# A change to a kernel

A Trainium2 kernel in raw Bass. Each change is traced through the code before it is run; then its result is given, and at the end why.

## The inputs

The reference program's inputs, by name, type and shape:

~~~text
L0_attn_x: float32 [1, 2048, 128]
L0_attn_ln_g: float32 [128]
L0_attn_ln_b: float32 [128]
L0_attn_w1_w: float32 [128, 128]
L0_attn_w1_b: float32 [128]
L0_attn_v1_w: float32 [128, 128]
L0_attn_v1_b: float32 [128]
L0_attn_w2_w: float32 [128, 128]
L0_attn_w2_b: float32 [128]
L0_attn_conv_w: float32 [128, 1, 3]
L0_attn_A_log: float32 [128, 16]
L0_attn_D_skip: float32 [128]
L0_attn_W_dt: float32 [128, 128]
L0_attn_b_dt: float32 [128]
L0_attn_W_B: float32 [128, 16]
L0_attn_W_C: float32 [128, 16]
L0_ffn_Wr: float32 [128, 8]
L0_ffn_br: float32 [8]
L0_ffn_W1: float32 [8, 128, 512]
L0_ffn_b1: float32 [8, 512]
L0_ffn_W2: float32 [8, 512, 128]
L0_ffn_b2: float32 [8, 128]
L0_c: float32 [1, 128]
L0_wmod: float32 [128, 768]
L1_attn_Wq: float32 [128, 128]
L1_attn_bq: float32 [128]
L1_attn_Wk: float32 [128, 128]
L1_attn_bk: float32 [128]
L1_attn_Wv: float32 [128, 128]
L1_attn_bv: float32 [128]
L1_attn_Wo: float32 [128, 128]
L1_attn_bo: float32 [128]
L1_ffn_router_w: float32 [8, 128]
L1_ffn_w1: float32 [8, 128, 512]
L1_ffn_w2: float32 [8, 512, 128]
L1_c: float32 [1, 128]
L1_wmod: float32 [128, 768]
~~~

## The kernel

This version passes the check below. Parts that the changes do not touch are left out, as marked.

~~~python
from contextlib import ExitStack
import numpy as np
import concourse.bass as bass
from concourse import mybir
F32 = mybir.dt.float32
BF16 = mybir.dt.bfloat16
ALU = mybir.AluOpType
ACT = mybir.ActivationFunctionType
AX = mybir.AxisListType
D = 128
L = 2048
C = 512
NC = L // C
TILES = L // 128
TPC = C // 128
HALF = L // 2
NS = 16
UNS = 4
EPS = 1e-5
COLS = ["ln_g", "ln_b", "w1_b", "v1_b", "w2_b", "b_dt", "D_skip", "conv0", "conv1", "conv2",
        "c0", "c1", "bq", "bk", "bo", "part1", "part2"]
COL = {n: i for i, n in enumerate(COLS)}
A_LOG = len(COLS)
NCOLS = A_LOG + NS
MATS = ["mean", "ident", "w1", "v1", "w2", "W_dt", "W_BC", "WqT", "WkT", "WvT", "WoT", "group", "rotate", "bv_rows"]
FIRST_MATS = 4
MAT = {n: i for i, n in enumerate(MATS)}
SA, CA, GA, SB, CB, GB = range(6)
NE = 8
HC = 4
CAP = 308
REP = 128 // NE
EARLY = 2
ROUND_MMS = 5
ROUNDS = 8
I32 = mybir.dt.int32
NH = 16
HD = D // NH
UN = 4
KT = TILES
SCALE = float(HD) ** -0.5
THETA = 10000.0
TWO_MINUS_ONES = float(np.array([0xBF80BF80], np.uint32).view(np.float32)[0])
SHIFT = 2
GROUP = 3 * HD
VM = 32
SPAN = L // HD
STORES = NC + 1
STACK_LOADS = 5
def maxima_stream():
    found = []
    for step in range(KT):
        found += [(step, "scores", (step, c)) for c in range(NC)]
        if step and step % 4 == 0:
            found.append((step, "row", step // 4 - 1))
    found.append((KT, "row", KT // 4 - 1))
    return found
STREAM = maxima_stream()
SN = len(STREAM)
RING = 3
assert SN % RING == 2
SCORES = KT * NC
ROWS = KT // 4
AHEAD = 2
def build(nc, xT_in, cols_in, mats_in, wmod_in, bcsel_in, router_in, digits_in, cos_in, sin_in, zero_in, spread_in, moe_in, out):
    with ExitStack() as ctx:
        def sb(name, shape, dt=F32):
            return ctx.enter_context(nc.sbuf_tensor(name, shape, dt))
        def phase():
            inner = ExitStack()
            return inner, lambda name, shape, dt=F32: inner.enter_context(nc.sbuf_tensor(name, shape, dt))
        def sem(name):
            return ctx.enter_context(nc.semaphore(name))
        psum = ctx.enter_context(nc.psum_tensor("psum", [128, 8, C], F32))
        def banks(b, n):
            return psum[:, b:b + n, :].rearrange("p b c -> p (b c)")
# ... lines 77 to 91 left out
        ln_xc = sb("ln_xc", [128, L])
# ... lines 93 to 96 left out
        def col(name):
            return cols[:, COL[name]:COL[name] + 1]
        def mat(name):
            return mats[:, MAT[name], :]
        def modc(layer, j):
            return mod[:, 6 * layer + j:6 * layer + j + 1]
# ... lines 103 to 119 left out
        gates_dram = [nc.dram_tensor(f"gates_dram{n}", (NE, L), F32).ap() for n in range(2)]
        ident_b = sb("ident_b", [128, 128], BF16)
        tile_max = sb("tile_max", [128, KT, NC])
        row_max = sb("row_max", [128, 4, 4])
        max_parts = sb("max_parts", [128, 4, 4, SHIFT], BF16)
# ... lines 125 to 164 left out
        attn_scope, attn_sb = phase()
# ... lines 166 to 169 left out
        attn_scope, attn_sb = phase()
        probs = attn_sb("probs", [128, 4, L])
        qk_parts = [attn_sb(n, [128, 3, L], BF16) for n in ("q_parts", "k_parts")]
# ... lines 173 to 175 left out
        q_stack = attn_sb("q_stack", [128, UN, L], BF16)
        k_stack = attn_sb("k_stack", [128, UN, L], BF16)
        v_all = attn_sb("v_all", [128, KT, NH, HD + 1])
# ... lines 179 to 181 left out
        parts_dram = [nc.dram_tensor(n, (128, 3, L), BF16).ap() for n in ("q_dram", "k_dram")]
        o_dram = nc.dram_tensor("o_dram", (128, NC, C), F32).ap()
        sums_dram = nc.dram_tensor("sums_dram", (NH, NC, C), F32).ap()
# ... lines 185 to 204 left out
        ln_xn_ready = sem("ln_xn_ready")
# ... lines 206 to 250 left out
        parts_stored = sem("parts_stored")
        stack_step, stacks_clear = sem("stack_step"), sem("stacks_clear")
        stack_in = [sem(f"stack_in{u}") for u in range(UN)]
        av_ps, v_pad, v_all_ready, v_head_ready = sem("av_ps"), sem("v_pad"), sem("v_all_ready"), sem("v_head_ready")
        s1_ps, s1_read, row_copied, max_step, max_parts_ready = (sem(n) for n in ("s1_ps", "s1_read", "row_copied", "max_step", "max_parts_ready"))
        s2_ps, p_ready, pv_done, o_copied = (sem(n) for n in ("s2_ps", "p_ready", "pv_done", "o_copied"))
# ... lines 257 to 273 left out
        def c_bank(hf, k):
            return 2 if k == 0 else (6, 4)[hf]
        def chunk(t, c):
            return t[:, c * C:(c + 1) * C]
        def half(t, hf):
            return t[:, hf * HALF:(hf + 1) * HALF]
        @block.sync
        def _(sp):
            sp.dma_start(cols[:], cols_in).then_inc(params_in, 16)
            sp.dma_start(mats[:, :FIRST_MATS], mats_in[:, :FIRST_MATS]).then_inc(params_in, 16)
            sp.dma_start(bcsel_f[:], bcsel_in).then_inc(params_in, 16)
            for c in range(NC):
                sp.dma_start(chunk(xT, c), chunk(xT_in, c)).then_inc(x_in[c], 16)
# ... lines 287 to 300 left out
                def gates(e, k):
                    sp.dma_start(gate_bc[:, k, :], gates_dram[layer][bass.ds(e, 1)].rearrange("o t -> (o t)").partition_broadcast(128)).then_inc(m["gates_in"][k], 16)
# ... lines 303 to 326 left out
            def attention():
                sp.wait_ge(ln_in_ready, 3 * NC)
                sp.dma_start(cosT[:], cos_in).then_inc(tables_in, 16)
                sp.dma_start(sinT[:], sin_in).then_inc(tables_in, 16)
                sp.dma_start(spread_sums[:], spread_in).then_inc(tables_in, 16)
                for hf in range(2):
                    sp.wait_ge(lo_ready, 4 * hf + 4)
                    sp.wait_ge(mid_ready, 4 * hf + 4)
                    for j in range(2):
                        at = slice(hf * HALF, (hf + 1) * HALF)
                        sp.dma_start(parts_dram[j][:, :, at], qk_parts[j][:, :, at]).then_inc(parts_stored, 16)
                sp.wait_ge(parts_stored, 64)
                sp.wait_ge(stacks_clear, 1)
                def stack(h, u):
                    rows = bass.ds(h * HD, HD)
                    q, k = q_stack[:, u, :], k_stack[:, u, :]
                    sp.dma_start(q[0:SHIFT].bitcast(F32), zero_in).then_inc(stack_in[u], 16)
                    q_rows = parts_dram[0][rows].rearrange("i b t -> (i b) t").unsqueeze(0).to_broadcast([3, GROUP, L])
                    sp.dma_start(q[SHIFT:SHIFT + 3 * GROUP], q_rows).then_inc(stack_in[u], 16)
                    for a in range(3):
                        lo = SHIFT + a * GROUP
                        k_rows = parts_dram[1][rows, a, :].unsqueeze(1).to_broadcast([HD, 3, L])
                        sp.dma_start(k[lo:lo + GROUP], k_rows).then_inc(stack_in[u], 16)
                def store(u, sums_at, o_at):
                    sp.dma_start(sums_at, o_sb[HD:128:32, u % 2, :]).then_inc(o_stored[u % 2], 16)
                    for j in range(NC):
                        sp.dma_start(o_at(j), o_sb[32 * j:32 * j + HD, u % 2, :]).then_inc(o_stored[u % 2], 16)
                for u in range(UN):
                    stack(u, u)
                with sp.Fori(0, NH // UN - 1) as i:
                    for u in range(UN):
                        h = i * UN + u
                        sp.wait_ge(o_copied, h + 2)
                        store(u, sums_dram[bass.ds(h, 1)].rearrange("o j t -> (o j) t"), lambda j: o_dram[bass.ds(h * HD, HD), j, :])
                        sp.wait_ge(s2_ps, h * 2 * KT + 2 * KT)
                        stack(h + UN, u)
                for u in range(UN):
                    h = NH - UN + u
                    sp.wait_ge(o_copied, h + 2)
                    if u == 0:
                        for k in range(2):
                            sp.wait_ge(o_stored[k], 16 * STORES * (1 + h // 2))
                        sp.dma_start(sums[0:h * HD, :], sums_dram[0:h].rearrange("h j t -> (h j t)").rearrange("(p t) -> p t", t=SPAN)).then_inc(o_in, 16)
                        sp.dma_start(attnT[0:h * HD, :], o_dram[0:h * HD].rearrange("r j t -> r (j t)")).then_inc(o_in, 16)
                    at = slice(h * HD, (h + 1) * HD)
                    store(u, sums[at, :], lambda j: attnT[at, j * C:(j + 1) * C])
# ... lines 373 to 380 left out
        def _(pe):
# ... lines 382 to 418 left out
            def ssm_inputs():
                for c in range(NC):
                    pe.wait_ge(normed_ready, c + 1)
                    mm(psum[:, c, :], mat("w1"), chunk(normT, c), start=True, stop=True).then_inc(x1_ps, 1)
                    mm(psum[:, 4 + c, :], mat("v1"), chunk(normT, c), start=True, stop=True).then_inc(v_ps, 1)
                pe.wait_ge(mats_loaded, 16)
                for c in range(NC):
                    pe.wait_ge(x1_ready, c + 1)
                    pe.wait_ge(v_ready, c + 1)
                    pe.wait_ge(u_ready, c + 1)
                    mm(psum[:, c, :], mat("W_dt"), chunk(uT, c), start=True, stop=True).then_inc(dt_ps, 1)
                    mm(psum[:, 4 + c, :], mat("W_BC"), chunk(uT, c), start=True, stop=True).then_inc(bc_ps, 1)
# ... lines 431 to 437 left out
                def spread_b(hf, n, column):
                    pe.wait_ge(b_copied, n)
                    spread(0, hf, column, b_bc_ready)
                def spread_c(hf, n, k, column):
                    pe.wait_ge(g_ready, n + 1)
                    spread(c_bank(hf, k), hf, column + NS, c_bc_ready)
# ... lines 444 to 579 left out
            def attention():
# ... lines 581 to 584 left out
                def ring(hs, p):
                    before, heads_back = (p - RING, 0) if p >= RING else ((SN - 2, SN - 1, SN - 3)[p], 1)
                    _, kind, x = STREAM[before]
                    if kind == "row":
                        pe.wait_ge(row_copied, hs * ROWS + (x + 1 + ROWS * (1 - heads_back)))
                    else:
                        qt, c = x
                        pe.wait_ge(s1_read, hs * SCORES + (qt * NC + c + 1 + RING - SCORES * heads_back))
                    return psum[:, 4 + p % RING, :]
                def maxima(hs, u, p, turn=0):
                    step, kind, x = STREAM[p]
                    if p == 0:
                        pe.wait_ge(stack_in[u], turn * (16 * STACK_LOADS) + 16 * STACK_LOADS)
                    bank = ring(hs, p)
                    if kind == "scores":
                        qt, c = x
                        i = mm(bank, q_stack[:, u, qt * 128:(qt + 1) * 128], k_stack[:, u, c * C:(c + 1) * C], start=True, stop=True)
                    else:
                        pe.wait_ge(max_parts_ready, hs * 4 + (x + 1))
                        for j in range(4):
                            i = mm(bank[0:SHIFT, j * 128:(j + 1) * 128], max_parts[:, x, j, :], ident_b[:], start=True, stop=True)
                    i.then_inc(s1_ps, 1)
                def scores(h, u, t):
                    if t == 0:
                        pe.wait_ge(row_copied, h * ROWS + 2 * ROWS)
                    pe.wait_ge(p_ready, h * 2 * KT + (t + 1))
                    kt, b = t // 2, t % 2
                    for j in range(2):
                        at = b * HALF + j * C
                        i = mm(psum[:, 2 * b + j, :], k_stack[:, u, kt * 128:(kt + 1) * 128], q_stack[:, u, at:at + C], start=True, stop=True)
                    i.then_inc(s2_ps, 1)
                def values(h, u, kt):
                    if kt == 0:
                        pe.wait_ge(v_head_ready, h + 1)
                        pe.wait_ge(o_copied, h + 1)
                    pe.wait_ge(p_ready, h * 2 * KT + (2 * kt + 4))
                    for j in range(NC):
                        i = mm(psum[32 * j:32 * j + VM, 7, :], v_head[:, u, kt, :], probs[:, kt % 4, j * C:(j + 1) * C],
                               start=kt == 0, stop=kt == KT - 1)
                    i.then_inc(pv_done, 1)
                def head(h, u, turn, following=NH):
                    for kt in range(KT):
                        s = kt + AHEAD
                        mine = [(1, p) for p in range(SN) if STREAM[p][0] == s]
                        if s >= KT:
                            mine += [(2, p) for p in range(SN) if STREAM[p][0] == s - KT]
                        mine = [(d, p) for d, p in mine if d <= following]
                        def take(n):
                            for d, p in mine[:n]:
                                maxima(h + d, (u + d) % UN, p, turn + (u + d) // UN)
                            del mine[:n]
                        late = s == KT
                        scores(h, u, 2 * kt)
                        take(0 if late else 1)
                        scores(h, u, 2 * kt + 1)
                        take(0 if late else 1)
                        if kt:
                            values(h, u, kt - 1)
                        take(len(mine))
                    values(h, u, KT - 1)
                for p in range(SN):
                    maxima(0, 0, p)
                for p in range(SN):
                    if STREAM[p][0] < AHEAD:
                        maxima(1, 1, p)
# ... lines 650 to 654 left out
            def attention_out():
                pe.wait_ge(inv_ready, 1)
                pe.wait_ge(p_ready, 2 + 2 * KT * NH)
                for i in range(HD):
                    j = mm(banks(0, 4)[:, i * SPAN:(i + 1) * SPAN], spread_sums[:, i, :], sums[:], start=True, stop=True)
                    if (i + 1) * SPAN % C == 0:
                        j.then_inc(inv_ps, 1)
                pe.wait_ge(o_copied, 1 + NH)
                for c in range(NC):
                    pe.wait_ge(attn_ready, c + 1)
                    mm(psum[:, 4 + c, :], mat("WoT"), chunk(attnT, c), start=True, stop=True).then_inc(wo_ps, 1)
# ... lines 666 to 681 left out
        def _(act):
# ... lines 683 to 733 left out
            def ssm_scan():
                act.wait_ge(negA_ready, 1)
                for hf in range(2):
                    act.wait_ge(dt_ready, hf + 1)
                    with act.Fori(0, NS // UNS) as i:
                        for k in range(UNS):
                            n = i * UNS + (hf * NS + k)
                            act.wait_ge(b_bc_ready, n + 1)
                            act.wait_ge(dBu_ready, n + 1)
                            f(ssm_b[:, k % 2, :], banks(0, 2), ACT.Identity).then_inc(b_copied, 1)
                            act.wait_ge(scan_done, n + 1)
                            f(ssm_dA[:, k % 2, :], half(dtT, hf), ACT.Exp,
                              scale=negA[:, bass.ds(i * UNS + k, 1)]).then_inc(dA_ready, 1)
# ... lines 747 to 754 left out
            def route(layer):
                m = ms[layer]
                act.wait_ge(m["route_step"], 3)
                f(rt["prob"][:], rt["logit"][:], ACT.Exp).then_inc(m["exp_ready"], 1)
# ... lines 759 to 810 left out
            def attention():
                act.sem_inc(p_ready, 2)
                act.sem_inc(o_copied, 1)
                for k in range(2):
                    act.sem_inc(o_stored[k], 16 * STORES)
                def row(hs, u, p):
                    act.wait_ge(s1_ps, hs * SN + (p + 1))
                    x = STREAM[p][2]
                    f(q_stack[0:SHIFT, u, x * C:(x + 1) * C], psum[0:SHIFT, 4 + p % RING, :], ACT.Identity).then_inc(row_copied, 1)
                def head(h, u, turn, following=True):
                    for t in range(2 * KT):
                        kt, b = t // 2, t % 2
                        act.wait_ge(s2_ps, h * 2 * KT + (t + 1))
                        if b == 0:
                            act.wait_ge(pv_done, h * KT + (kt + 1))
                        f(probs[:, kt % 4, b * HALF:(b + 1) * HALF], banks(2 * b, 2), ACT.Exp, scale=SCALE).then_inc(p_ready, 1)
                        for p in range(SN):
                            at = 2 * (STREAM[p][0] - AHEAD) + (1 if STREAM[p][0] == KT else 2)
                            if following and STREAM[p][1] == "row" and t == at:
                                row(h + 1, (u + 1) % UN, p)
                    act.wait_ge(pv_done, h * KT + (KT + 4))
                    act.wait_ge(o_stored[u % 2], turn * (16 * STORES * UN // 2) + 16 * STORES * (u // 2 + 1))
                    f(o_sb[:, u % 2, :], psum[:, 7, :], ACT.Identity).then_inc(o_copied, 1)
                act.sem_inc(row_copied, ROWS)
                for p in range(SN):
                    if STREAM[p][1] == "row":
                        row(0, 0, p)
                with act.Fori(0, NH // UN - 1) as i:
                    for u in range(UN):
                        head(i * UN + u, u, i)
                for u in range(UN):
                    head(NH - UN + u, u, NH // UN - 1, following=u < UN - 1)
            def attention_out():
                for c in range(NC):
                    act.wait_ge(wo_ps, c + 1)
                    if c >= 2:
                        act.wait_ge(ln_in_ready, 3 * NC + c - 1)
                    f(proj_o[:, c % 2, :], psum[:, 4 + c, :], ACT.Identity, bias=gated_bo[:],
                      scale=modc(1, GA)).then_inc(wo_o_ready, 1)
# ... lines 850 to 865 left out
        def _(pool):
            g = nc.gpsimd
            def ssm_inputs():
                for hf in range(2):
                    pool.wait_ge(bc_r1_ready, hf + 1)
                    g.tensor_copy(half(bc_p2, hf), half(bc_r1, hf)).then_inc(bc_p2_ready, 1)
            def ssm_scan():
                for hf in range(2):
                    pool.wait_ge(dtu_ready, hf + 1)
                    with pool.Fori(0, NS // UNS) as i:
                        for k in range(UNS):
                            n = i * UNS + (hf * NS + k)
                            pool.wait_ge(b_copied, n + 1)
                            pool.wait_ge(scan_done, n + 1)
                            g.tensor_tensor(ssm_dBu[:, k % 2, :], half(dtuT, hf), ssm_b[:, k % 2, :], ALU.mult).then_inc(dBu_ready, 1)
            def experts(layer):
                m = ms[layer]
                def add(n, tb, gated_sem, value):
                    pool.wait_ge(gated_sem, value)
                    pool.wait_ge(m["acc_done"], n + 2)
                    g.tensor_tensor(chunk(moe_acc, tb), chunk(moe_acc, tb), gated[:, tb % 2, :],
                                    ALU.add).then_inc(m["acc_done"], 1)
                if layer == 0:
                    pool.sem_inc(m["acc_done"], 2 + NC)
                    for n in range(NC, EARLY * NC):
                        add(n, n % NC, early_gated, n + 1)
                else:
                    pool.sem_inc(m["acc_done"], 1)
                    pool.wait_ge(ln_in_ready, 2 * NC * (layer + 1))
                    g.memset(moe_acc[:], 0.0).then_inc(m["acc_done"], 1)
                with pool.Fori(0 if layer else 1, NE // 2) as i:
                    for k in range(2):
                        for tb in range(NC):
                            n = i * 2 * NC + (k * NC + tb)
                            add(n, tb, m["out_gated"], n + 3)
            def attention_inputs():
                pool.wait_ge(ln_in_ready, 3 * NC)
                pool.wait_ge(tables_in, 48)
                for m in range(2 * NC):
                    c, j = m // 2, m % 2
                    pool.wait_ge(qk_raw, m + 1)
                    if m >= 2:
                        pool.wait_ge(roped, m - 1)
                    g.tensor_tensor(rope_cos[:, m % 2, :], chunk(qkT[j], c), chunk(cosT, c), ALU.mult).then_inc(cos_ready, 1)
                for t in (q_stack, k_stack):
                    g.memset(t[:].bitcast(F32), 0.0).then_inc(stack_step, 1)
                pool.wait_ge(stack_step, 2)
                g.memset(k_stack[0:SHIFT].bitcast(F32), TWO_MINUS_ONES).then_inc(stacks_clear, 1)
                g.memset(v_head[:], 0.0).then_inc(v_pad, 1)
                g.memset(v_all[:, :, :, HD:HD + 1], 1.0).then_inc(v_pad, 1)
            def attention():
                pool.wait_ge(v_pad, 2)
                pool.wait_ge(v_all_ready, TILES)
                def head(h, u):
                    g.tensor_copy(v_head[:, u, :, 0:HD + 1], v_all[:, :, bass.ds(h, 1), :].rearrange("p k o d -> p k (o d)")).then_inc(v_head_ready, 1)
                for u in range(UN):
                    head(u, u)
                with pool.Fori(1, NH // UN) as i:
                    for u in range(UN):
                        pool.wait_ge(pv_done, i * (UN * KT) + (KT * (u - UN + 1) + 4))
                        head(i * UN + u, u)
            ssm_inputs()
# ... lines 928 to 933 left out
        def _(dve):
# ... lines 935 to 1060 left out
                def wide(t):
                    return t[:].unsqueeze(2).to_broadcast([128, TILES, NE])
                def each(t):
                    return t.unsqueeze(1).to_broadcast([128, TILES, NE])
# ... lines 1065 to 1106 left out
                    v.tensor_scalar(thr["add"][:], psum[:, 6, 0:1], -1.0, digit_size[:, at], ALU.add, ALU.mult).then_inc(m["thr_step"], 1)
# ... lines 1108 to 1155 left out
            def attention_inputs():
# ... lines 1157 to 1164 left out
                def rest(m):
                    c, j = m // 2, m % 2
                    if m >= 2:
                        dve.wait_ge(lo_ready, m - 1)
                    dve.wait_ge(hi_ready, m + 1)
                    dve.wait_ge(roped, m + 1)
                    v.tensor_tensor(qk_rest[:, m % 2, :], chunk(qkT[j], c), chunk(qk_parts[j][:, 0, :], c), ALU.subtract).then_inc(rest_ready, 1)
                def low(m):
                    c, j = m // 2, m % 2
                    dve.wait_ge(mid_ready, m + 1)
                    dve.wait_ge(rest_ready, m + 1)
                    v.tensor_tensor(chunk(qk_parts[j][:, 2, :], c), qk_rest[:, m % 2, :], chunk(qk_parts[j][:, 1, :], c), ALU.subtract).then_inc(lo_ready, 1)
# ... lines 1177 to 1183 left out
                dve.wait_ge(v_pad, 2)
                dve.wait_ge(mats_loaded, 16)
                bv = mat("bv_rows").rearrange("p (h d) -> p h d", h=NH)
                for t in range(TILES):
                    dve.wait_ge(av_ps, TPC * (t // TPC) + TPC)
                    src = psum[:, t // TPC, (t % TPC) * 128:(t % TPC + 1) * 128].rearrange("p (h d) -> p h d", h=NH)
                    v.tensor_tensor(v_all[:, t, :, 0:HD], src, bv, ALU.add).then_inc(v_all_ready, 1)
            def attention():
                dve.sem_inc(s1_read, RING)
                def head(hs, u):
                    for p in range(SN):
                        step, kind, x = STREAM[p]
                        if kind == "row":
                            continue
                        qt, c = x
                        dve.wait_ge(s1_ps, hs * SN + (p + 1))
                        v.tensor_reduce(tile_max[:, qt, c:c + 1], psum[:, 4 + p % RING, :], AX.X, ALU.max).then_inc(s1_read, 1)
                        if qt % 4 == 3 and c == NC - 1:
                            g = qt // 4
                            dve.wait_ge(s1_read, hs * SCORES + ((qt + 1) * NC + RING))
                            v.tensor_reduce(row_max[:, g, :], tile_max[:, 4 * g:4 * g + 4, :], AX.X, ALU.max).then_inc(max_step, 1)
                            dve.wait_ge(max_step, hs * 8 + (2 * g + 1))
                            v.tensor_copy(max_parts[:, g, :, 0], row_max[:, g, :]).then_inc(max_step, 1)
                            dve.wait_ge(max_step, hs * 8 + (2 * g + 2))
                            v.tensor_tensor(max_parts[:, g, :, 1], row_max[:, g, :], max_parts[:, g, :, 0], ALU.subtract).then_inc(max_parts_ready, 1)
                with dve.Fori(0, NH // UN) as i:
                    for u in range(UN):
                        head(i * UN + u, u)
                dve.wait_ge(o_in, 32)
                for k in range(2):
                    dve.wait_ge(o_stored[k], 16 * STORES * (1 + NH // 2))
                v.reciprocal(sums[:], sums[:]).then_inc(inv_ready, 1)
                for c in range(NC):
                    dve.wait_ge(inv_ps, c + 1)
                    v.tensor_tensor(chunk(attnT, c), chunk(attnT, c), psum[:, c, :], ALU.mult).then_inc(attn_ready, 1)
# ... lines 1219 to 1235 left out
def kernel(**inputs):
# ... lines 1237 to 1245 left out
    angles = np.tile(np.repeat(np.arange(L, dtype=np.float32)[:, None] * inv_freq[None, :], 2, axis=1), (1, NH)).T
# ... lines 1247 to 1274 left out
    arrays = {"xT_in": g["L0_attn_x"][0].T, "cols_in": cols, "mats_in": mats, "wmod_in": wmod, "bcsel_in": bcsel,
              "router_in": router, "digits_in": digit.astype(np.int32),
              "cos_in": np.cos(angles), "sin_in": np.sin(angles), "zero_in": np.zeros((SHIFT, L // 2), np.float32),
# ... lines 1278 to 1287 left out
    ins = {k: nc.dram_tensor(k, a.shape, mybir.dt.from_np(a.dtype), kind="ExternalInput").ap() for k, a in arrays.items()}
    moe_in = [[ins.pop(n) for n in e] for e in expert_arrays]
    out = nc.dram_tensor("outT", (128, L), F32, kind="ExternalOutput").ap()
# ... lines 1291 to 1294 left out
~~~

## The check

Each version is built for the chip and then run in the instruction-level simulator with its race detector on. The run must end, and the outputs must be finite and agree with the reference within bounds. A version can fail by a data race, a semaphore race, a deadlock, NaN or inf, wrong values, a read of memory that it has not written, or a refusal by the build. The simulator fills memory that was never written with NaN and refuses most reads of bytes that still belong to an earlier tile.

## Change 1, to the kernel above

~~~diff
--- before.py
+++ after.py
@@ -42,27 +42,31 @@
 THETA = 10000.0
 TWO_MINUS_ONES = float(np.array([0xBF80BF80], np.uint32).view(np.float32)[0])
 SHIFT = 2
-GROUP = 3 * HD
 VM = 32
 SPAN = L // HD
 STORES = NC + 1
-STACK_LOADS = 5
-def maxima_stream():
-    found = []
-    for step in range(KT):
-        found += [(step, "scores", (step, c)) for c in range(NC)]
-        if step and step % 4 == 0:
-            found.append((step, "row", step // 4 - 1))
-    found.append((KT, "row", KT // 4 - 1))
-    return found
-STREAM = maxima_stream()
-SN = len(STREAM)
+PAIRED = 3 * HD
+MAIN = 2 * PAIRED + 2 * HD
+EXT = 64
+STACK_LOADS = 14
+def maxima_order():
+    order = []
+    for hf in range(2):
+        for j in range(TPC):
+            for c in range(NC):
+                order += [(8 * hf + TPC * side + j, c, side) for side in range(2)]
+    return order
+MAXIMA = maxima_order()
+SN = len(MAXIMA)
 RING = 3
-assert SN % RING == 2
-SCORES = KT * NC
-ROWS = KT // 4
-AHEAD = 2
-def build(nc, xT_in, cols_in, mats_in, wmod_in, bcsel_in, router_in, digits_in, cos_in, sin_in, zero_in, spread_in, moe_in, out):
+LEAD = 4
+ROW0_AFTER = 10
+ENTRIES = 2 * KT + 2
+def entry(kt, hf):
+    return 2 * kt + hf + (kt > ROW0_AFTER)
+ROW0 = 2 * ROW0_AFTER + 2
+ROW1 = ENTRIES - 1
+def build(nc, xT_in, cols_in, mats_in, wmod_in, bcsel_in, router_in, digits_in, cos_in, sin_in, spread_in, moe_in, out):
     with ExitStack() as ctx:
         def sb(name, shape, dt=F32):
             return ctx.enter_context(nc.sbuf_tensor(name, shape, dt))
@@ -120,8 +124,9 @@
         gates_dram = [nc.dram_tensor(f"gates_dram{n}", (NE, L), F32).ap() for n in range(2)]
         ident_b = sb("ident_b", [128, 128], BF16)
         tile_max = sb("tile_max", [128, KT, NC])
-        row_max = sb("row_max", [128, 4, 4])
-        max_parts = sb("max_parts", [128, 4, 4, SHIFT], BF16)
+        row_max = sb("row_max", [128, KT, 1])
+        no_shift = sb("no_shift", [128, KT // 2, 1])
+        max_parts = sb("max_parts", [128, KT, SHIFT], BF16)
         gated_bo = sb("gated_bo", [128, 1])
         o_sb = sb("o_sb", [128, 2, C])
         sums = sb("sums", [128, SPAN])
@@ -173,13 +178,16 @@
         rope_cos = attn_sb("rope_cos", [128, 2, C])
         rope_sin = attn_sb("rope_sin", [128, 2, C])
         qk_rest = attn_sb("qk_rest", [128, 2, C])
-        q_stack = attn_sb("q_stack", [128, UN, L], BF16)
+        q_stack = attn_sb("q_stack", [128, UN, 2, HALF], BF16)
         k_stack = attn_sb("k_stack", [128, UN, L], BF16)
+        k_ext = [attn_sb("k_ext", [128, 2, L], BF16)[:],
+                 ln_xc[:].bitcast(BF16).rearrange("p (u t) -> p u t", u=2)]
         v_all = attn_sb("v_all", [128, KT, NH, HD + 1])
         v_head = attn_sb("v_head", [128, UN, KT, VM])
         attn_scope.close()
         attnT = h0T
-        parts_dram = [nc.dram_tensor(n, (128, 3, L), BF16).ap() for n in ("q_dram", "k_dram")]
+        q_dram = nc.dram_tensor("q_dram", (128, 3, 2, 2, C), BF16).ap()
+        k_dram = nc.dram_tensor("k_dram", (128, 3, L), BF16).ap()
         o_dram = nc.dram_tensor("o_dram", (128, NC, C), F32).ap()
         sums_dram = nc.dram_tensor("sums_dram", (NH, NC, C), F32).ap()
         params_in = sem("params_in")
@@ -249,10 +257,11 @@
         cos_ready, sin_ready, roped = sem("cos_ready"), sem("sin_ready"), sem("roped")
         hi_ready, rest_ready, mid_ready, lo_ready = (sem(n) for n in ("hi_ready", "rest_ready", "mid_ready", "lo_ready"))
         parts_stored = sem("parts_stored")
-        stack_step, stacks_clear = sem("stack_step"), sem("stacks_clear")
+        stack_zeroed, stacks_clear = sem("stack_zeroed"), sem("stacks_clear")
         stack_in = [sem(f"stack_in{u}") for u in range(UN)]
         av_ps, v_pad, v_all_ready, v_head_ready = sem("av_ps"), sem("v_pad"), sem("v_all_ready"), sem("v_head_ready")
-        s1_ps, s1_read, row_copied, max_step, max_parts_ready = (sem(n) for n in ("s1_ps", "s1_read", "row_copied", "max_step", "max_parts_ready"))
+        s1_ps, s1_read = sem("s1_ps"), sem("s1_read")
+        row_max_ready, max_hi_ready, max_parts_ready = (sem(n) for n in ("row_max_ready", "max_hi_ready", "max_parts_ready"))
         s2_ps, p_ready, pv_done, o_copied = (sem(n) for n in ("s2_ps", "p_ready", "pv_done", "o_copied"))
         o_stored = [sem(f"o_stored{k}") for k in range(2)]
         o_in, inv_ready, inv_ps = (sem(n) for n in ("o_in", "inv_ready", "inv_ps"))
@@ -277,6 +286,25 @@
             return t[:, c * C:(c + 1) * C]
         def half(t, hf):
             return t[:, hf * HALF:(hf + 1) * HALF]
+        def side_rows(side):
+            return slice(EXT * side, EXT * (side + 1))
+        def load_q(eng, h, u):
+            rows, stack = bass.ds(h * HD, HD), q_stack[:, u]
+            for side in range(2):
+                lo = EXT * side
+                every = q_dram[rows, :, side].rearrange("i b f t -> (i b) (f t)")
+                eng.dma_start(stack[lo:lo + 2 * PAIRED, 0, :], every.unsqueeze(0).to_broadcast([2, PAIRED, HALF])).then_inc(stack_in[u], 16)
+                eng.dma_start(stack[lo + 2 * PAIRED:lo + MAIN, 0, :], q_dram[rows, 0:2, side].rearrange("i b f t -> i b (f t)")).then_inc(stack_in[u], 16)
+                eng.dma_start(stack[lo + SHIFT:lo + SHIFT + HD, 1, :], q_dram[rows, 2, side].rearrange("i f t -> i (f t)")).then_inc(stack_in[u], 16)
+        def load_k(eng, h, u):
+            rows, stack, ext = bass.ds(h * HD, HD), k_stack[:, u, :], k_ext[u // 2][:, u % 2, :]
+            for side in range(2):
+                lo = EXT * side
+                for a in range(3):
+                    times = 3 if a < 2 else 2
+                    at = lo + a * PAIRED
+                    eng.dma_start(stack[at:at + times * HD], k_dram[rows, a, :].unsqueeze(1).to_broadcast([HD, times, L])).then_inc(stack_in[u], 16)
+                eng.dma_start(ext[lo + SHIFT:lo + SHIFT + HD], k_dram[rows, 2, :]).then_inc(stack_in[u], 16)
         @block.sync
         def _(sp):
             sp.dma_start(cols[:], cols_in).then_inc(params_in, 16)
@@ -332,34 +360,29 @@
                 for hf in range(2):
                     sp.wait_ge(lo_ready, 4 * hf + 4)
                     sp.wait_ge(mid_ready, 4 * hf + 4)
-                    for j in range(2):
-                        at = slice(hf * HALF, (hf + 1) * HALF)
-                        sp.dma_start(parts_dram[j][:, :, at], qk_parts[j][:, :, at]).then_inc(parts_stored, 16)
-                sp.wait_ge(parts_stored, 64)
-                sp.wait_ge(stacks_clear, 1)
-                def stack(h, u):
-                    rows = bass.ds(h * HD, HD)
-                    q, k = q_stack[:, u, :], k_stack[:, u, :]
-                    sp.dma_start(q[0:SHIFT].bitcast(F32), zero_in).then_inc(stack_in[u], 16)
-                    q_rows = parts_dram[0][rows].rearrange("i b t -> (i b) t").unsqueeze(0).to_broadcast([3, GROUP, L])
-                    sp.dma_start(q[SHIFT:SHIFT + 3 * GROUP], q_rows).then_inc(stack_in[u], 16)
-                    for a in range(3):
-                        lo = SHIFT + a * GROUP
-                        k_rows = parts_dram[1][rows, a, :].unsqueeze(1).to_broadcast([HD, 3, L])
-                        sp.dma_start(k[lo:lo + GROUP], k_rows).then_inc(stack_in[u], 16)
+                    at = slice(hf * HALF, (hf + 1) * HALF)
+                    for side in range(2):
+                        c = 2 * hf + side
+                        sp.dma_start(q_dram[:, :, side, hf, :], qk_parts[0][:, :, c * C:(c + 1) * C]).then_inc(parts_stored, 16)
+                    sp.dma_start(k_dram[:, :, at], qk_parts[1][:, :, at]).then_inc(parts_stored, 16)
+                sp.wait_ge(parts_stored, 96)
+                sp.wait_ge(stacks_clear, 4)
                 def store(u, sums_at, o_at):
                     sp.dma_start(sums_at, o_sb[HD:128:32, u % 2, :]).then_inc(o_stored[u % 2], 16)
                     for j in range(NC):
                         sp.dma_start(o_at(j), o_sb[32 * j:32 * j + HD, u % 2, :]).then_inc(o_stored[u % 2], 16)
-                for u in range(UN):
-                    stack(u, u)
+                load_q(sp, 0, 0)
+                for u in range(1, UN):
+                    load_q(sp, u, u)
+                    load_k(sp, u, u)
                 with sp.Fori(0, NH // UN - 1) as i:
                     for u in range(UN):
                         h = i * UN + u
                         sp.wait_ge(o_copied, h + 2)
                         store(u, sums_dram[bass.ds(h, 1)].rearrange("o j t -> (o j) t"), lambda j: o_dram[bass.ds(h * HD, HD), j, :])
-                        sp.wait_ge(s2_ps, h * 2 * KT + 2 * KT)
-                        stack(h + UN, u)
+                        sp.wait_ge(s2_ps, h * ENTRIES + ENTRIES + 1)
+                        load_q(sp, h + UN, u)
+                        load_k(sp, h + UN, u)
                 for u in range(UN):
                     h = NH - UN + u
                     sp.wait_ge(o_copied, h + 2)
@@ -582,71 +605,74 @@
                 pe.wait_ge(v_all_ready, TILES)
                 pe.wait_ge(sin_ready, 2 * NC)
                 pe.sem_inc(pv_done, 4)
-                def ring(hs, p):
-                    before, heads_back = (p - RING, 0) if p >= RING else ((SN - 2, SN - 1, SN - 3)[p], 1)
-                    _, kind, x = STREAM[before]
-                    if kind == "row":
-                        pe.wait_ge(row_copied, hs * ROWS + (x + 1 + ROWS * (1 - heads_back)))
+                def ring(hs, u, p):
+                    bank = (u + p) % RING
+                    if p >= RING:
+                        pe.wait_ge(s1_read, hs * SN + (SN + p - RING + 1))
                     else:
-                        qt, c = x
-                        pe.wait_ge(s1_read, hs * SCORES + (qt * NC + c + 1 + RING - SCORES * heads_back))
-                    return psum[:, 4 + p % RING, :]
+                        before = max(q for q in range(SN) if ((u - 1) % UN + q) % RING == bank)
+                        pe.wait_ge(s1_read, hs * SN + (before + 1))
+                    return psum[:, 4 + bank, :]
                 def maxima(hs, u, p, turn=0):
-                    step, kind, x = STREAM[p]
+                    qt, c, side = MAXIMA[p]
                     if p == 0:
                         pe.wait_ge(stack_in[u], turn * (16 * STACK_LOADS) + 16 * STACK_LOADS)
-                    bank = ring(hs, p)
-                    if kind == "scores":
-                        qt, c = x
-                        i = mm(bank, q_stack[:, u, qt * 128:(qt + 1) * 128], k_stack[:, u, c * C:(c + 1) * C], start=True, stop=True)
-                    else:
-                        pe.wait_ge(max_parts_ready, hs * 4 + (x + 1))
-                        for j in range(4):
-                            i = mm(bank[0:SHIFT, j * 128:(j + 1) * 128], max_parts[:, x, j, :], ident_b[:], start=True, stop=True)
-                    i.then_inc(s1_ps, 1)
-                def scores(h, u, t):
-                    if t == 0:
-                        pe.wait_ge(row_copied, h * ROWS + 2 * ROWS)
-                    pe.wait_ge(p_ready, h * 2 * KT + (t + 1))
-                    kt, b = t // 2, t % 2
-                    for j in range(2):
-                        at = b * HALF + j * C
-                        i = mm(psum[:, 2 * b + j, :], k_stack[:, u, kt * 128:(kt + 1) * 128], q_stack[:, u, at:at + C], start=True, stop=True)
+                    bank = ring(hs, u, p)
+                    at = qt // 8 * C + qt % TPC * 128
+                    mm(bank, q_stack[side_rows(side), u, 0, at:at + 128], k_stack[side_rows(side), u, c * C:(c + 1) * C],
+                       start=True, stop=True).then_inc(s1_ps, 1)
+                def row(hs, hf, g, slot):
+                    pe.wait_ge(max_parts_ready, hs * 2 + (hf + 3))
+                    pe.wait_ge(p_ready, g + 1)
+                    for j in range(8):
+                        side = j // TPC
+                        i = mm(psum[EXT * side:EXT * side + SHIFT, 2 * slot + side, j % TPC * 128:(j % TPC + 1) * 128],
+                               max_parts[:, 8 * hf + j, :], ident_b[:], start=True, stop=True)
                     i.then_inc(s2_ps, 1)
+                def scores(h, u, kt, hf, part, side):
+                    slot = entry(kt, hf) % 2
+                    k = (k_stack[:, u, :], k_ext[u // 2][:, u % 2, :])[part]
+                    at = hf * C
+                    return mm(psum[:, 2 * slot + side, :], k[side_rows(side), kt * 128:(kt + 1) * 128],
+                              q_stack[side_rows(side), u, part, at:at + C], start=part == 0, stop=part == 1)
                 def values(h, u, kt):
                     if kt == 0:
                         pe.wait_ge(v_head_ready, h + 1)
                         pe.wait_ge(o_copied, h + 1)
-                    pe.wait_ge(p_ready, h * 2 * KT + (2 * kt + 4))
+                    pe.wait_ge(p_ready, h * ENTRIES + (entry(kt, 1) + 5))
                     for j in range(NC):
                         i = mm(psum[32 * j:32 * j + VM, 7, :], v_head[:, u, kt, :], probs[:, kt % 4, j * C:(j + 1) * C],
                                start=kt == 0, stop=kt == KT - 1)
                     i.then_inc(pv_done, 1)
                 def head(h, u, turn, following=NH):
+                    def ahead(e):
+                        d, q = (1, e + LEAD) if e + LEAD < 2 * KT else (2, e + LEAD - 2 * KT)
+                        if d > following:
+                            return [lambda: None] * 2
+                        return [lambda p=p: maxima(h + d, (u + d) % UN, p, turn + (u + d) // UN) for p in (2 * q, 2 * q + 1)]
                     for kt in range(KT):
-                        s = kt + AHEAD
-                        mine = [(1, p) for p in range(SN) if STREAM[p][0] == s]
-                        if s >= KT:
-                            mine += [(2, p) for p in range(SN) if STREAM[p][0] == s - KT]
-                        mine = [(d, p) for d, p in mine if d <= following]
-                        def take(n):
-                            for d, p in mine[:n]:
-                                maxima(h + d, (u + d) % UN, p, turn + (u + d) // UN)
-                            del mine[:n]
-                        late = s == KT
-                        scores(h, u, 2 * kt)
-                        take(0 if late else 1)
-                        scores(h, u, 2 * kt + 1)
-                        take(0 if late else 1)
+                        for hf in range(2):
+                            upper, lower = ahead(2 * kt + hf)
+                            upper()
+                            pe.wait_ge(p_ready, h * ENTRIES + (entry(kt, hf) + 3))
+                            scores(h, u, kt, hf, 0, 1)
+                            scores(h, u, kt, hf, 0, 0)
+                            scores(h, u, kt, hf, 1, 1)
+                            scores(h, u, kt, hf, 1, 0).then_inc(s2_ps, 1)
+                            lower()
                         if kt:
                             values(h, u, kt - 1)
-                        take(len(mine))
+                        if following and kt == ROW0_AFTER:
+                            row(h + 1, 0, h * ENTRIES + (2 + ROW0), ROW0 % 2)
+                    if following:
+                        row(h + 1, 1, h * ENTRIES + (2 + ROW1), ROW1 % 2)
                     values(h, u, KT - 1)
                 for p in range(SN):
                     maxima(0, 0, p)
-                for p in range(SN):
-                    if STREAM[p][0] < AHEAD:
-                        maxima(1, 1, p)
+                for p in range(2 * LEAD):
+                    maxima(1, 1, p)
+                for hf in range(2):
+                    row(0, hf, hf, hf)
                 with pe.Fori(0, NH // UN - 1) as i:
                     for u in range(UN):
                         head(i * UN + u, u, i)
@@ -654,7 +680,7 @@
                     head(NH - UN + u, u, NH // UN - 1, following=UN - 1 - u)
             def attention_out():
                 pe.wait_ge(inv_ready, 1)
-                pe.wait_ge(p_ready, 2 + 2 * KT * NH)
+                pe.wait_ge(p_ready, 2 + 2 + ENTRIES * NH - 2)
                 for i in range(HD):
                     j = mm(banks(0, 4)[:, i * SPAN:(i + 1) * SPAN], spread_sums[:, i, :], sums[:], start=True, stop=True)
                     if (i + 1) * SPAN % C == 0:
@@ -813,28 +839,39 @@
                 act.sem_inc(o_copied, 1)
                 for k in range(2):
                     act.sem_inc(o_stored[k], 16 * STORES)
-                def row(hs, u, p):
-                    act.wait_ge(s1_ps, hs * SN + (p + 1))
-                    x = STREAM[p][2]
-                    f(q_stack[0:SHIFT, u, x * C:(x + 1) * C], psum[0:SHIFT, 4 + p % RING, :], ACT.Identity).then_inc(row_copied, 1)
+                act.wait_ge(parts_stored, 96)
+                act.wait_ge(stacks_clear, 4)
+                load_k(act, 0, 0)
+                def row(u, hf, g, slot):
+                    act.wait_ge(s2_ps, g + 1)
+                    for side in range(2):
+                        at = slice(EXT * side, EXT * side + SHIFT)
+                        i = f(q_stack[at, u, 1, hf * C:(hf + 1) * C], psum[at, 2 * slot + side, :], ACT.Identity)
+                    i.then_inc(p_ready, 1)
+                def exponentials(h, kt, hf):
+                    slot = entry(kt, hf) % 2
+                    act.wait_ge(s2_ps, h * ENTRIES + (entry(kt, hf) + 3))
+                    if hf == 0:
+                        act.wait_ge(pv_done, h * KT + (kt + 1))
+                    f(probs[:, kt % 4, hf * HALF:(hf + 1) * HALF], banks(2 * slot, 2), ACT.Exp, scale=SCALE).then_inc(p_ready, 1)
                 def head(h, u, turn, following=True):
-                    for t in range(2 * KT):
-                        kt, b = t // 2, t % 2
-                        act.wait_ge(s2_ps, h * 2 * KT + (t + 1))
-                        if b == 0:
-                            act.wait_ge(pv_done, h * KT + (kt + 1))
-                        f(probs[:, kt % 4, b * HALF:(b + 1) * HALF], banks(2 * b, 2), ACT.Exp, scale=SCALE).then_inc(p_ready, 1)
-                        for p in range(SN):
-                            at = 2 * (STREAM[p][0] - AHEAD) + (1 if STREAM[p][0] == KT else 2)
-                            if following and STREAM[p][1] == "row" and t == at:
-                                row(h + 1, (u + 1) % UN, p)
+                    for kt in range(KT):
+                        for hf in range(2):
+                            if kt:
+                                exponentials(h, kt, hf)
+                        if following and kt == ROW0_AFTER:
+                            row((u + 1) % UN, 0, h * ENTRIES + (2 + ROW0), ROW0 % 2)
+                    if following:
+                        row((u + 1) % UN, 1, h * ENTRIES + (2 + ROW1), ROW1 % 2)
+                        for hf in range(2):
+                            exponentials(h + 1, 0, hf)
                     act.wait_ge(pv_done, h * KT + (KT + 4))
                     act.wait_ge(o_stored[u % 2], turn * (16 * STORES * UN // 2) + 16 * STORES * (u // 2 + 1))
                     f(o_sb[:, u % 2, :], psum[:, 7, :], ACT.Identity).then_inc(o_copied, 1)
-                act.sem_inc(row_copied, ROWS)
-                for p in range(SN):
-                    if STREAM[p][1] == "row":
-                        row(0, 0, p)
+                for hf in range(2):
+                    row(0, hf, hf, hf)
+                for hf in range(2):
+                    exponentials(0, 0, hf)
                 with act.Fori(0, NH // UN - 1) as i:
                     for u in range(UN):
                         head(i * UN + u, u, i)
@@ -907,23 +944,50 @@
                     if m >= 2:
                         pool.wait_ge(roped, m - 1)
                     g.tensor_tensor(rope_cos[:, m % 2, :], chunk(qkT[j], c), chunk(cosT, c), ALU.mult).then_inc(cos_ready, 1)
-                for t in (q_stack, k_stack):
-                    g.memset(t[:].bitcast(F32), 0.0).then_inc(stack_step, 1)
-                pool.wait_ge(stack_step, 2)
-                g.memset(k_stack[0:SHIFT].bitcast(F32), TWO_MINUS_ONES).then_inc(stacks_clear, 1)
+                pool.wait_ge(ln_xn_ready, 4 * NC)
+                for t in k_ext:
+                    g.memset(t.bitcast(F32), 0.0).then_inc(stack_zeroed, 1)
+                g.memset(q_stack[:, :, 1, :].bitcast(F32), 0.0).then_inc(stack_zeroed, 1)
+                for side in range(2):
+                    for n, t in enumerate(k_ext):
+                        pool.wait_ge(stack_zeroed, 3)
+                        if side or n:
+                            pool.wait_ge(stacks_clear, 2 * side + n)
+                        g.memset(t[EXT * side:EXT * side + SHIFT].bitcast(F32), TWO_MINUS_ONES).then_inc(stacks_clear, 1)
+                pool.wait_ge(stacks_clear, 4)
+                g.memset(no_shift[:], 0.0).then_inc(v_pad, 1)
                 g.memset(v_head[:], 0.0).then_inc(v_pad, 1)
                 g.memset(v_all[:, :, :, HD:HD + 1], 1.0).then_inc(v_pad, 1)
             def attention():
-                pool.wait_ge(v_pad, 2)
+                pool.wait_ge(v_pad, 3)
                 pool.wait_ge(v_all_ready, TILES)
-                def head(h, u):
+                def head_values(h, u):
                     g.tensor_copy(v_head[:, u, :, 0:HD + 1], v_all[:, :, bass.ds(h, 1), :].rearrange("p k o d -> p k (o d)")).then_inc(v_head_ready, 1)
+                def row_maxima(hs, hf):
+                    n = hs * 2 + (hf + 1)
+                    tiles = slice(8 * hf, 8 * hf + 8)
+                    pool.wait_ge(row_max_ready, n)
+                    if not (isinstance(hs, int) and hs == 0):
+                        pool.wait_ge(s2_ps, hs * ENTRIES + (2 - ENTRIES))
+                    g.tensor_tensor(max_parts[:, tiles, 0:1], row_max[:, tiles, :], no_shift[:], ALU.add).then_inc(max_hi_ready, 1)
+                    pool.wait_ge(max_hi_ready, n)
+                    g.tensor_tensor(max_parts[:, tiles, 1:2], row_max[:, tiles, :], max_parts[:, tiles, 0:1], ALU.subtract).then_inc(max_parts_ready, 1)
+                def head(h, u, more=True):
+                    for hf in range(2):
+                        row_maxima(h, hf)
+                    if more:
+                        if not isinstance(h, int) or h >= 2:
+                            pool.wait_ge(pv_done, h * KT + (4 - KT))
+                        head_values(h + 2, (u + 2) % UN)
+                for u in range(2):
+                    head_values(u, u)
                 for u in range(UN):
                     head(u, u)
-                with pool.Fori(1, NH // UN) as i:
+                with pool.Fori(1, NH // UN - 1) as i:
                     for u in range(UN):
-                        pool.wait_ge(pv_done, i * (UN * KT) + (KT * (u - UN + 1) + 4))
                         head(i * UN + u, u)
+                for u in range(UN):
+                    head(NH - UN + u, u, more=u < 2)
             ssm_inputs()
             ssm_scan()
             experts(0)
@@ -1181,7 +1245,7 @@
                         rest(m - 1)
                     if 0 <= m - 2:
                         low(m - 2)
-                dve.wait_ge(v_pad, 2)
+                dve.wait_ge(v_pad, 3)
                 dve.wait_ge(mats_loaded, 16)
                 bv = mat("bv_rows").rearrange("p (h d) -> p h d", h=NH)
                 for t in range(TILES):
@@ -1189,23 +1253,22 @@
                     src = psum[:, t // TPC, (t % TPC) * 128:(t % TPC + 1) * 128].rearrange("p (h d) -> p h d", h=NH)
                     v.tensor_tensor(v_all[:, t, :, 0:HD], src, bv, ALU.add).then_inc(v_all_ready, 1)
             def attention():
-                dve.sem_inc(s1_read, RING)
+                dve.sem_inc(s1_read, SN)
+                dve.sem_inc(max_parts_ready, 2)
+                def row_maxima(hs, hf):
+                    tiles = slice(8 * hf, 8 * hf + 8)
+                    dve.wait_ge(s1_read, hs * SN + (SN + SN // 2 * (hf + 1)))
+                    dve.wait_ge(max_parts_ready, hs * 2 + (hf + 1))
+                    v.tensor_reduce(row_max[:, tiles, 0], tile_max[:, tiles, :], AX.X, ALU.max).then_inc(row_max_ready, 1)
                 def head(hs, u):
                     for p in range(SN):
-                        step, kind, x = STREAM[p]
-                        if kind == "row":
-                            continue
-                        qt, c = x
+                        qt, c, _ = MAXIMA[p]
+                        bank = 4 + (u + p) % RING
                         dve.wait_ge(s1_ps, hs * SN + (p + 1))
-                        v.tensor_reduce(tile_max[:, qt, c:c + 1], psum[:, 4 + p % RING, :], AX.X, ALU.max).then_inc(s1_read, 1)
-                        if qt % 4 == 3 and c == NC - 1:
-                            g = qt // 4
-                            dve.wait_ge(s1_read, hs * SCORES + ((qt + 1) * NC + RING))
-                            v.tensor_reduce(row_max[:, g, :], tile_max[:, 4 * g:4 * g + 4, :], AX.X, ALU.max).then_inc(max_step, 1)
-                            dve.wait_ge(max_step, hs * 8 + (2 * g + 1))
-                            v.tensor_copy(max_parts[:, g, :, 0], row_max[:, g, :]).then_inc(max_step, 1)
-                            dve.wait_ge(max_step, hs * 8 + (2 * g + 2))
-                            v.tensor_tensor(max_parts[:, g, :, 1], row_max[:, g, :], max_parts[:, g, :, 0], ALU.subtract).then_inc(max_parts_ready, 1)
+                        v.tensor_reduce(tile_max[:, qt, c:c + 1], psum[:, bank, :], AX.X, ALU.max).then_inc(s1_read, 1)
+                        if p == SN // 2 + 1:
+                            row_maxima(hs, 0)
+                    row_maxima(hs, 1)
                 with dve.Fori(0, NH // UN) as i:
                     for u in range(UN):
                         head(i * UN + u, u)
@@ -1274,7 +1337,7 @@
         np.broadcast_to(g["L0_ffn_br"], (128, NE)), np.broadcast_to((2.0 ** shifts).astype(np.float32), (128, ROUNDS))], 1)
     arrays = {"xT_in": g["L0_attn_x"][0].T, "cols_in": cols, "mats_in": mats, "wmod_in": wmod, "bcsel_in": bcsel,
               "router_in": router, "digits_in": digit.astype(np.int32),
-              "cos_in": np.cos(angles), "sin_in": np.sin(angles), "zero_in": np.zeros((SHIFT, L // 2), np.float32),
+              "cos_in": np.cos(angles), "sin_in": np.sin(angles),
               "spread_in": spread}
     expert_arrays = [
         {"w1_0": g["L0_ffn_W1"], "w2_0": g["L0_ffn_W2"].reshape(NE, HC, 128, D).transpose(0, 2, 1, 3),
~~~

### Trace

**Step 1. Inventory, in diff order.**
- Constants: MAIN = 64, EXT = 64, STACK_LOADS = 14, MAXIMA with SN = 64, LEAD = 4, ROW0_AFTER = 10, ENTRIES = 34, `entry()`, ROW0 = 22, ROW1 = 33. `zero_in` goes.
- SBUF: `row_max`, `max_parts` reshaped, `no_shift` new; `q_stack` is [128,4,2,1024]; `k_ext` is one new 8 KiB tile plus a bf16 view of `ln_xc`.
- DRAM: `q_dram` split by side, `k_dram`.
- Semaphores: `stack_zeroed`, `row_max_ready`, `max_hi_ready` new; `stack_step`, `row_copied`, `max_step` removed.
- `load_q`, `load_k` helpers; SP stores and reloads recounted.
- PE: ring banks 4 to 6, `row` into banks 0 to 3, two-part scores on 64-row halves, new head order; `attention_out` wait.
- ACT: `load_k(act, 0, 0)`, `row`, `exponentials`, new head order.
- Pool: memsets, `row_maxima`, `head_values`.
- DVE: `row_maxima`, banks by `u + p`.
- Host: `zero_in` removed.

**Step 2. Do the stack rows pair up and get filled?** Main rows of a side: q has 24 rows twice (48), then 16, making 64. k has 24, 24 and 16. For a = 2, k row 2i+b meets q row 2i+b of parts 0:2. The ninth product, q2·k2, sits in part 1 at rows lo+2 to lo+9. Other part 1 rows are zeroed and rows 0:2 of each `k_ext` side hold −1. All 128 main rows are written by DMA.

**Step 3. Load counts.** `load_q` issues 3 per side and `load_k` 4 per side: 14 loads, 224 per turn, matching `16 * STACK_LOADS`. Stores to DRAM: 3 per half, 96 in all, matching `parts_stored, 96`. `stacks_clear` ends at 4, each memset chained by a wait. `v_pad` ends at 3 and both printed waits ask for 3.

**Step 4. Is `ln_xc` free when Pool zeroes it?** The wait is `ln_xn_ready, 4 * NC`. `ln_in_ready` thresholds 2·NC for the first experts, 3·NC for attention and 4·NC for the second experts fit a fourth normalisation being attention's. `layer_norms` is partly left out, so this is consistent but not proved.

**Step 5. Ring.** Bank is (u+p)%3. Head u=3 ends at (3+63)%3 = 0, and head u=0 starts on bank 0. `before` gives q=63, wait hs·64+64, which is the read of that last entry given the initial 64. For p=3 the wait is hs·64+65, the read of p=0. Closed. Sides of one pair use different banks, so different row tiles do not share one.

**Step 6. Entry numbering, head 0.** Two initial rows have indices 0 and 1. Scores (0,0) has index 2; PE waits p_ready ≥ 3, which is the initial 2 plus row 0. ACT waits s2_ps ≥ 3. Scores (0,1) waits for 4, so the second row copy is in. At kt=10: entries 20 and 21, row 22, then entry(11,0) = 23. Last scores entry is 32, ROW1 is 33. Parities agree with the slots because 34 and 2 are even.

**Step 7. A middle head, h=5.** Initially s2_ps = 2+170 = 172. Scores (0,0) raises it to 173 and ACT waits 170+0+3 = 173. After kt=10 it is 194, the row makes 195, scores (11,0) makes 196, and ACT waits 170+23+3 = 196. SP reload waits 5·34+35 = 205: the last scores, index 204, brings exactly 205. Closed.

**Step 8. Row maxima.** `max_parts_ready` starts at 2; after (hs,hf) it is 2hs+hf+3, the PE wait. DVE finishes half 0 at p=33, issued at e=12 (kt=6), before kt=10. Half 1 ends at e=27 (kt=13). Pool's WAR wait (hs−1)·34+2 is the count after the preceding head's last row matmul. Closed. ACT's `row` puts one increment on the second of two copies; the Trainium skill's PSUM page calls the ScalarE queue strict FIFO, but the order of completion the detector credits stays slightly open.

**Step 9. v_head.** Pool at head h waits 4+16(h−1), head h−2 finished, before filling slot (h+2)%4. The calls cover heads 0 to 15. Closed.

**Step 10. Does the numbering hold in the last head?** For h=15 PE is called with `following=UN - 1 - u` = 0 and ACT with `following=u < UN - 1` = False. Both rows are skipped: `if following and kt == ROW0_AFTER`. But `entry` still returns `2 * kt + hf + (kt > ROW0_AFTER)`, with no argument for this. Head 14 has following = 1 and emits its rows, so the start is the regular one. Let B = 15·34 = 510.
- Start: s2_ps = B+2 = 512. p_ready, once ACT has taken every earlier entry, = B+4 = 514.
- kt=0 to 10 give 22 scores: s2_ps = 534, p_ready = 536.
- PE, scores (11,0): waits p_ready ≥ 510+23+3 = 536. Met. It issues; s2_ps = 535.
- ACT, exponentials(15,11,0): waits s2_ps ≥ 510+23+3 = 536. Only 535 is there.
- PE, scores (11,1): waits p_ready ≥ 510+24+3 = 537. Only 536 is there, and only ACT's blocked exponential would raise it.

Between them, `ahead` returns `lambda: None` twice, so no PE work intervenes. `values` comes after both scores of kt and raises only `pv_done`.

**Step 11. Could another increment rescue it?** The replaced PE and ACT attention blocks show s2_ps raised only by `row` and `scores`, and p_ready by the initial 2, `row` and `exponentials`. Independently, `values(15, u, 15)` waits p_ready ≥ 510+32+5 = 547, while the total is 2+2+512+30 = 546. `attention_out` itself expects 2+2+544−2 = 546. The final value wait is therefore beyond the grand total, which confirms the missing row.

**Step 12. Remaining places.** The new `k_ext` tile adds 8 KiB; the SBUF total cannot be formed from the printed lines. Pool operands are all SBUF; PE outputs start at partitions 0 or 64. `q_dram` slices merge as rearranged. No earlier fault is found.

**Step 13. Weighing.** The certain fault is in head 15: PE at scores (11,1) waits for ACT, and ACT at exponentials (11,0) waits for an s2_ps increment that only PE could give. It occurs on every schedule. The unseen normalisation count, the space total and ACT's unsignalled first copy are only possible faults. The forecast is a deadlock in the last attention head.

Verdict before the run: it deadlocks (chance of passing: 3 in 100).

### Result

The version deadlocked.

~~~text
DeadlockException: Deadlock detected!
simulate(): machine quiescent with 53 timeline(s) still parked — deadlock:
  core 0 I-10767: parked on SemWait { wait: SyncWait { sync_type: semaphore, id: 198, ant_name: Some("o_stored1"), wait_mode: sem_ge_imm, wait_value: Some(720), wait_reg: None }, receive_overhead_ns: 7 }
  core 0 I-536: parked on SemWait { wait: SyncWait { sync_type: semaphore, id: 196, ant_name: Some("o_copied"), wait_mode: sem_ge_imm, wait_value: Some(17), wait_reg: None }, receive_overhead_ns: 0 }
  core 0 I-5721: parked on SemWait { wait: SyncWait { sync_type: semaphore, id: 194, ant_name: Some("p_ready"), wait_mode: sem_ge_imm, wait_value: Some(537), wait_reg: None }, receive_overhead_ns: 29 }
[cut]
~~~

## Trying a fix

Step 10 already found this fault. `p_ready` 537 is PE's wait before scores (11,1) of head 15. `o_copied` 17 and `o_stored1` 720 are the later waits for head 15's output and its stores. The message is cut. The repair must number head 15 without its absent rows.

~~~diff
--- before.py
+++ after.py
@@ -63,6 +63,6 @@
 ROW0_AFTER = 10
 ENTRIES = 2 * KT + 2
-def entry(kt, hf):
-    return 2 * kt + hf + (kt > ROW0_AFTER)
+def entry(kt, hf, rows=True):
+    return 2 * kt + hf + (1 if rows and kt > ROW0_AFTER else 0)
 ROW0 = 2 * ROW0_AFTER + 2
 ROW1 = ENTRIES - 1
@@ -630,15 +630,15 @@
                                max_parts[:, 8 * hf + j, :], ident_b[:], start=True, stop=True)
                     i.then_inc(s2_ps, 1)
-                def scores(h, u, kt, hf, part, side):
-                    slot = entry(kt, hf) % 2
+                def scores(h, u, kt, hf, part, side, rows):
+                    slot = entry(kt, hf, rows) % 2
                     k = (k_stack[:, u, :], k_ext[u // 2][:, u % 2, :])[part]
                     at = hf * C
                     return mm(psum[:, 2 * slot + side, :], k[side_rows(side), kt * 128:(kt + 1) * 128],
                               q_stack[side_rows(side), u, part, at:at + C], start=part == 0, stop=part == 1)
-                def values(h, u, kt):
+                def values(h, u, kt, rows):
                     if kt == 0:
                         pe.wait_ge(v_head_ready, h + 1)
                         pe.wait_ge(o_copied, h + 1)
-                    pe.wait_ge(p_ready, h * ENTRIES + (entry(kt, 1) + 5))
+                    pe.wait_ge(p_ready, h * ENTRIES + (entry(kt, 1, rows) + 5))
                     for j in range(NC):
                         i = mm(psum[32 * j:32 * j + VM, 7, :], v_head[:, u, kt, :], probs[:, kt % 4, j * C:(j + 1) * C],
@@ -655,17 +655,17 @@
                             upper, lower = ahead(2 * kt + hf)
                             upper()
-                            pe.wait_ge(p_ready, h * ENTRIES + (entry(kt, hf) + 3))
-                            scores(h, u, kt, hf, 0, 1)
-                            scores(h, u, kt, hf, 0, 0)
-                            scores(h, u, kt, hf, 1, 1)
-                            scores(h, u, kt, hf, 1, 0).then_inc(s2_ps, 1)
+                            pe.wait_ge(p_ready, h * ENTRIES + (entry(kt, hf, following) + 3))
+                            scores(h, u, kt, hf, 0, 1, following)
+                            scores(h, u, kt, hf, 0, 0, following)
+                            scores(h, u, kt, hf, 1, 1, following)
+                            scores(h, u, kt, hf, 1, 0, following).then_inc(s2_ps, 1)
                             lower()
                         if kt:
-                            values(h, u, kt - 1)
+                            values(h, u, kt - 1, following)
                         if following and kt == ROW0_AFTER:
                             row(h + 1, 0, h * ENTRIES + (2 + ROW0), ROW0 % 2)
                     if following:
                         row(h + 1, 1, h * ENTRIES + (2 + ROW1), ROW1 % 2)
-                    values(h, u, KT - 1)
+                    values(h, u, KT - 1, following)
                 for p in range(SN):
                     maxima(0, 0, p)
@@ -849,7 +849,7 @@
                         i = f(q_stack[at, u, 1, hf * C:(hf + 1) * C], psum[at, 2 * slot + side, :], ACT.Identity)
                     i.then_inc(p_ready, 1)
-                def exponentials(h, kt, hf):
-                    slot = entry(kt, hf) % 2
-                    act.wait_ge(s2_ps, h * ENTRIES + (entry(kt, hf) + 3))
+                def exponentials(h, kt, hf, rows=True):
+                    slot = entry(kt, hf, rows) % 2
+                    act.wait_ge(s2_ps, h * ENTRIES + (entry(kt, hf, rows) + 3))
                     if hf == 0:
                         act.wait_ge(pv_done, h * KT + (kt + 1))
@@ -859,5 +859,5 @@
                         for hf in range(2):
                             if kt:
-                                exponentials(h, kt, hf)
+                                exponentials(h, kt, hf, following)
                         if following and kt == ROW0_AFTER:
                             row((u + 1) % UN, 0, h * ENTRIES + (2 + ROW0), ROW0 % 2)
~~~

In head 15, scores (11,0) becomes entry 22: PE waits 535 of 536 and ACT waits 535, which PE supplies. Slots keep alternating and PE and ACT agree on them. The last values wait becomes 546, the grand total that `attention_out` also uses. Earlier heads keep their numbers. The remaining risk is a fault hidden behind the deadlock, such as the reuse of `ln_xc` or wrong values, since the end of the kernel has not yet run. Chance of passing: 86 in 100.

The patched version passed the check.

The pass confirms that head 15's entries now match the increments, and that no second fault hid behind the deadlock for this check; the patched version was not run on a chip. The patch cures the fault: the thresholds and the slots follow the entries that exist. It adds no wait and gives up no part of the change. No run tested a hunk alone, and the printed code shows no other place to mend.

## Why change 1 failed

The deciding rule is in the code: `wait_ge` needs a count that its producers can reach without work that itself depends on that wait, so a position in a shared sequence may count only increments that are really made. In the original kernel rows counted on `row_copied`, so `p_ready` and `s2_ps` advanced by `2 * KT` in every head, the last included. A chip would hang too (not run): the Trainium skill's page on debugging hangs lists unsatisfiable semaphore waits as a cause.

The trace in hindsight. Step 10 decided it, and step 11's comparison with the total bore it out; both recount correctly.

Step 12 is false in "PE outputs start at partitions 0 or 64": `values` writes `psum[32 * j:32 * j + VM, 7, :]`, starting at 0, 32, 64 and 96. This does not touch the finding. Step 5's "different row tiles do not share one" holds only within a pair: entries p and p+3 of one head use the same ring bank from opposite sides, and it is the `s1_read` wait in `ring` that keeps them apart. Step 4's 2·NC for the first experts is in no printed wait: `2 * NC * (layer + 1)` stands in the `else` branch, which layer 0 does not take.

Step 4 rested on left-out lines of `layer_norms`, and step 12 left the SBUF total open. The failing version was built and simulated, and the patched version passed with both unchanged, which settles them for the check. The same pass settles step 8's doubt about the unsignalled first copy for the checker only.

To carry over. When optional work shares a numbered semaphore sequence with other work, recount the waits in the head that skips it, and compare the last wait with the total of all increments.
